# A change to a kernel

A Trainium2 kernel in raw Bass. Each change is traced through the code before it is run; then its result is given, and at the end why.

## The inputs

From the reference program:

~~~python
kernel_name = 'mk_cond_seq_d2_seqx_r8_49dce4'
~~~

The reference program's inputs, by name, type and shape:

~~~text
x: float32 [32, 32, 128]
cond_2048: float32 [32, 256]
mask_BxS_ik0: int32 [32, 32]
L0_cond_ln_g: float32 [128]
L0_cond_ln_b: float32 [128]
L0_cond_ada_w: float32 [384, 256]
L0_cond_ada_b: float32 [384]
L0_cond_in_proj_w: float32 [512, 128]
L0_cond_conv_w: float32 [256, 4]
L0_cond_conv_b: float32 [256]
L0_cond_x_proj_w: float32 [96, 256]
L0_cond_dt_proj_w: float32 [256, 64]
L0_cond_dt_proj_b: float32 [256]
L0_cond_A_log: float32 [256, 16]
L0_cond_D_param: float32 [256]
L0_cond_out_proj_w: float32 [128, 256]
L1_cond_norm_scale: float32 [128]
L1_cond_norm_bias: float32 [128]
L1_cond_Wq: float32 [128, 128]
L1_cond_bq: float32 [128]
L1_cond_Wk: float32 [128, 128]
L1_cond_bk: float32 [128]
L1_cond_Wv: float32 [128, 128]
L1_cond_bv: float32 [128]
L1_cond_film_emb_W: float32 [256, 256]
L1_cond_film_emb_b: float32 [256]
L1_cond_film_norm_scale: float32 [128]
L1_cond_film_norm_bias: float32 [128]
L1_cond_film_out_W: float32 [128, 128]
L1_cond_film_out_b: float32 [128]
~~~

## The kernel

This version passes the check below. Parts that the changes do not touch are left out, as marked.

~~~python
import concourse.bass as bass
from concourse import mybir
from contextlib import ExitStack
B, S, D = 32, 32, 128
DI, N, R, CONV = 256, 16, 64, 4
HEAD = 8
E = 256
EPS = 1e-5
P = 128
HALVES = DI // P
CHUNKS = 2
CB_ = B // CHUNKS
CT = CB_ * S
TILES = CT // P
TB = P // S
KC = E // P
PARTS = 3
BCR = 2 * N
MASKED = -1e30
# ... lines 20 to 31 left out
def mamba_attention_kernel(nc, x, pack_ada, pack_ssm, pack_att, rows, key_rows, mask_row, mask_tok, film_ob, out):
    fp32, bf16, i32 = mybir.dt.float32, mybir.dt.bfloat16, mybir.dt.int32
    ALU, ACT, AX = mybir.AluOpType, mybir.ActivationFunctionType, mybir.AxisListType
    with ExitStack() as ctx:
        def sb(name, shape, dt=fp32):
            return ctx.enter_context(nc.sbuf_tensor(name, shape, dt))
# ... lines 38 to 50 left out
        key_rhs = sb("key_rhs", [2, B * S])
        mask_row_i = sb("mask_row_i", [1, B * S], i32)
        mask_tok_i = sb("mask_tok_i", [P, CHUNKS * TILES], i32)
# ... lines 54 to 58 left out
        def att(name):
            return att_sb[:, at_att[name][0]:at_att[name][1]]
# ... lines 61 to 74 left out
        film_w = att("film_w").rearrange("p (k e) -> p k e", k=KC)
        heads = att("heads")
        bq_row, bv_row, ones_row = (rows_sb[0:1, i * D:(i + 1) * D] for i in range(3))
        cond_s = sb("cond_s", [P, KC, B])
        adas = sb("adas", [P, 3, B])
        ln_tmp = sb("ln_tmp", [P, B])
        ln_mul = sb("ln_mul", [P, B])
        ln_add = sb("ln_add", [P, B])
        films = sb("films", [P, 2, B])
# ... lines 84 to 90 stand in the diff
        sel = sb("sel", [PARTS * BCR, BCR, P], bf16)
        diag_d = sb("diag_d", [P, HALVES, P])
        valid = sb("valid", [P, CHUNKS * TILES])
        half_neg = sb("half_neg", [P, TILES])
        def per_chunk(name, shape, dt=fp32):
# ... lines 96 to 112 stand in the diff
        g = shared("g", [P, HALVES, CT])
        x1 = shared("x1", [P, TILES, D])
        x1b = shared("x1b", [P, TILES, D])
        x1n = shared("x1n", [P, CT])
        k_max = shared("k_max", [P, CB_])
        k_exp = shared("k_exp", [P, CT])
        k_sum = shared("k_sum", [P, CB_])
        k_den = shared("k_den", [P, CB_])
        k_inv = shared("k_inv", [P, CB_])
        k_soft = shared("k_soft", [P, CT])
        q_max = shared("q_max", [P, TILES * D // HEAD])
        q_exp = shared("q_exp", [P, TILES * D])
        q_sum = shared("q_sum", [P, TILES * D // HEAD])
        q_inv = shared("q_inv", [P, TILES * D // HEAD])
        v_sb = shared("v_sb", [P, TILES, D])
# ... lines 128 to 137 stand in the diff
        state = sb("state", [P, RH, HALVES, CT])
        hc = sb("hc", [P, RC, HALVES, CT])
        y_ps = [pb(f"y_ps{h}", [P, CT]) for h in range(HALVES)]
        c_ps = [pb(f"c_ps{i}", [P, CT]) for i in range(2)]
        b_ps = pb("b_ps", [P, CT])
        w0, w1, w2 = (pb(f"w{i}", [P, CT]) for i in range(3))
# ... lines 144 to 150 stand in the diff
            dtu_ready b_mm b_copied drive_ready decay_ready scan_done c_mm hc_ready y_mm
            g_ready proj_mm gated_ready x1_ready x1b_ready stat1 aggr1 var1 rstd1 hat1 hat1_T x1n_ready
            k_mm k_max_ready k_sub_ready k_exp_ready k_sum_ready k_den_ready k_inv_ready k_soft_ready
            q_mm q_max_ready q_sub_ready q_exp_ready q_sum_ready q_inv_ready v_mm v_ready
            q_T q_cm_ready k_T k_big_ready kv_mm kv_ready y1_mm y1_ready
            stat2 aggr2 var2 rstd2 hat2 hat2_T fm_ready fh_ready fs_ready fo_mm res_ready""".split()
        s = {name: sem(name) for name in names}
        def batches(ap):
            return ap.rearrange("p (b t) -> p b t", t=S)
        def over_steps(ap):
            return ap.unsqueeze(2).broadcast_to([P, CB_, S])
# ... lines 162 to 165 left out
        def mine(c):
            return slice(c * CB_, (c + 1) * CB_)
        def tiled(ap):
            return ap.rearrange("p (t e) -> p t e", e=D)
# ... lines 170 to 184 left out
        def _(gp):
            tt, ts = nc.gpsimd.tensor_tensor, nc.gpsimd.tensor_scalar
            def rstd(k, buf, c):
# ... lines 188 to 191 left out
            def drive_step(i):
                c = i // N
                if i % N == 0:
                    gp.wait_ge(s["dtu_ready"], HALVES * (c + 1))
                gp.wait_ge(s["b_copied"], i + 1)
                if i >= RD:
                    gp.wait_ge(s["scan_done"], i - RD + 1)
                tt(drive[:, i % RD, :, :], dtu[c][:, :, :],
                   b_bc[:, i % RB, :].unsqueeze(1).broadcast_to([P, HALVES, CT]), ALU.mult).then_inc(s["drive_ready"], 1)
            nc.gpsimd.memset(half_neg[:, :], -0.5).then_inc(s["cleared"], 1)
            nc.gpsimd.memset(decay[:, :, :, :].rearrange("p r h (b t) -> p (r h b) t", t=S)[:, :, 0:1], 0.0)\
                .then_inc(s["cleared"], 1)
            nc.gpsimd.memset(key_rhs[:, :], 1.0).then_inc(s["cleared"], 1)
            nc.gpsimd.memset(k_big[:, :, :, :], 0.0).then_inc(s["cleared"], 1)
            rstd(0, ln0, 0)
            gp.wait_ge(ssm_in, 16)
            ts(sel[:, :, :], sel_seed.unsqueeze(2).broadcast_to([PARTS * BCR, BCR, P]), 1.0, 0.0, ALU.mult, ALU.add)\
                .then_inc(s["const_gp"], 1)
            for h in range(HALVES):
                ts(diag_d[:, h, :], ident, d_skip[:, h:h + 1], 0.0, ALU.mult, ALU.add).then_inc(s["const_gp"], 1)
            def late_sums(c):
                gp.wait_ge(s["x1_ready"], c + 1)
# ... lines 214 to 241 stand in the diff
            rstd(2, ln2, 1)
        @block.scalar
        def _(act):
            A = nc.scalar.activation
# ... lines 246 to 248 left out
            A(cond_s[:, :, :].rearrange("p k b -> p (k b)"), cond_in, ACT.Silu).then_inc(s["cond_ready"], 1)
            def conv_start(c):
                for h, bank in enumerate((w1, w2)):
                    act.wait_ge(s["x_mm"], HALVES * c + h + 1)
                    A(u[c][:, h, :], bank[:, :], ACT.Identity, bias=conv_b[:, h:h + 1],
                      scale=conv_w[:, h, CONV - 1:CONV]).then_inc(s["conv_first"], 1)
            def silu_u(c):
                for h in range(HALVES):
                    act.wait_ge(s["conv_tap"], HALVES * (CONV - 1) * c + HALVES * (CONV - 2) + h + 1)
                    A(u[c][:, h, :], u[c][:, h, :], ACT.Silu).then_inc(s["u_ready"], 1)
            def silu_z(c, banks):
                for h, bank in enumerate(banks):
                    act.wait_ge(s["z_mm"], HALVES * c + h + 1)
                    A(z_s[c][:, h, :], bank[:, :], ACT.Silu).then_inc(s["z_ready"], 1)
            def copy_dt_rows(c):
                act.wait_ge(s["dtr_mm"], c + 1)
                A(dt_r[c][:, :], w0[0:R, :], ACT.Copy).then_inc(s["dtr_ready"], 1)
# ... lines 266 to 271 stand in the diff
                    A(sp[c][:, h, :], bank[:, :], ACT.Abs, bias=dt_b[:, h:h + 1]).then_inc(s["sp_abs"], 1)
# ... lines 273 to 278 stand in the diff
                    act.wait_ge(s["sp_exp_ready"], HALVES * c + h + 1)
                    A(sp[c][:, h, :], sp[c][:, h, :], ACT.Ln, bias=1.0).then_inc(s["sp_ready"], 1)
            def decays(i):
                c, n = i // N, i % N
                if n == 0:
                    act.wait_ge(s["dt_ready"], HALVES * (c + 1))
                    act.wait_ge(s["a_ready"], 1)
                    act.wait_ge(s["cleared"], 2)
                if i >= RD:
                    act.wait_ge(s["scan_done"], i - RD + 1)
                for h in range(HALVES):
                    A(batches(decay[:, i % RD, h, :])[:, :, 1:S], batches(dt[c][:, h, :])[:, :, 1:S], ACT.Exp,
                      scale=a_neg[:, h * N + n:h * N + n + 1]).then_inc(s["decay_ready"], 1)
            def copy_b(i):
                act.wait_ge(s["b_mm"], i + 1)
                if i >= RB:
                    act.wait_ge(s["drive_ready"], i - RB + 1)
                A(b_bc[:, i % RB, :], b_ps[:, :], ACT.Copy).then_inc(s["b_copied"], 1)
            def x1_affine(c):
# ... lines 298 to 300 left out
                A(x1n[c][:, :], w1[:, :], ACT.Identity, bias=att("norm_b"), scale=att("norm_s"))\
                    .then_inc(s["x1n_ready"], 1)
            def values(c):
                act.wait_ge(s["v_mm"], c + 1)
# ... lines 305 to 313 stand in the diff
                act.wait_ge(s["q_T"], c + 1)
                A(q_cm[c][:, :], w0[:, :], ACT.Copy).then_inc(s["q_cm_ready"], 1)
                act.wait_ge(s["k_T"], c + 1)
                act.wait_ge(s["cleared"], 4)
                if c:
                    act.wait_ge(s["kv_mm"], TILES * c)
                for j in range(TB):
                    A(k_big[j * S:(j + 1) * S, :, j, :], tiled(w2[j * S:(j + 1) * S, :]), ACT.Copy)\
                        .then_inc(s["k_big_ready"], 1)
            def film_silu(c):
                act.wait_ge(s["fh_ready"], c + 1)
# ... lines 325 to 376 stand in the diff
                for t in range(TILES):
                    V.bn_aggr(buf["mv"][c][:, t, :], buf["stats"][c][:, t, :]).then_inc(s[f"aggr{k}"], 1)
                dve.wait_ge(s[f"aggr{k}"], TILES * (c + 1))
                V.tensor_scalar(buf["var"][c][:, :], buf["mv"][c][:, :, 1:2].rearrange("p t o -> p (t o)"), EPS, None,
                                ALU.add).then_inc(s[f"var{k}"], 1)
            def normalise(k, buf, c, src):
                dve.wait_ge(s[f"rstd{k}"], c + 1)
                for t in range(TILES):
                    V.tensor_scalar(buf["hat"][c][:, t, :], src(t), buf["mv"][c][:, t, 0:1], buf["rstd"][c][:, t:t + 1],
                                    ALU.subtract, ALU.mult).then_inc(s[f"hat{k}"], 1)
            def x_tile(c):
                return lambda t: x_sb[:, c * TILES + t, :]
            def adaptive(c):
# ... lines 390 to 400 stand in the diff
                        else:
                            dve.wait_ge(s["conv_tap"], HALVES * ((CONV - 1) * c + back - 2) + h + 1)
                        V.scalar_tensor_tensor(
                            out=batches(u[c][:, h, :])[:, :, back:S], in0=batches(bank[:, :])[:, :, 0:S - back],
# ... lines 405 to 414 stand in the diff
                    V.tensor_copy(bc_parts[c][r, :], bc_rest[c][r, :]).then_inc(s["bc_mid"], 1)
                dve.wait_ge(s["bc_mid"], 2 * (c + 1))
                V.tensor_tensor(bc_parts[c][r, :], bc_rest[c][r, :], bc_parts[c][r, :], ALU.subtract)\
                    .then_inc(s["bc_ready"], 1)
            def relu_dt(c):
                for h, bank in enumerate((w1, w2)):
# ... lines 421 to 431 stand in the diff
                    V.tensor_tensor(dtu[c][:, h, :], dt[c][:, h, :], u[c][:, h, :], ALU.mult).then_inc(s["dtu_ready"], 1)
            def scan(i):
                dve.wait_ge(s["decay_ready"], HALVES * (i + 1))
                dve.wait_ge(s["drive_ready"], i + 1)
                if i >= RH:
                    dve.wait_ge(s["hc_ready"], i - RH + 1)
                V.tensor_tensor_scan(state[:, i % RH, :, :].rearrange("p h t -> p (h t)"),
                                     decay[:, i % RD, :, :].rearrange("p h t -> p (h t)"),
                                     drive[:, i % RD, :, :].rearrange("p h t -> p (h t)"),
                                     0.0, ALU.mult, ALU.add).then_inc(s["scan_done"], 1)
# ... lines 442 to 449 left out
            def gate_z(c):
                dve.wait_ge(s["y_mm"], N * (c + 1))
                dve.wait_ge(s["z_ready"], HALVES * (c + 1))
                for h in range(HALVES):
                    V.tensor_tensor(g[c][:, h, :], y_ps[h][:, :], z_s[c][:, h, :], ALU.mult).then_inc(s["g_ready"], 1)
            def residual(c):
                dve.wait_ge(s["proj_mm"], c + 1)
                dve.wait_ge(s["gate_ready"], 2)
                V.tensor_tensor(x1[c][:, :, :], tiled(w0[:, :]), gate_tok[:, c * TILES:(c + 1) * TILES, :], ALU.mult)\
                    .then_inc(s["gated_ready"], 1)
# ... lines 460 to 467 stand in the diff
                dve.wait_ge(s["k_max_ready"], c + 1)
                V.tensor_tensor(batches(k_exp[c][:, :]), batches(w2[:, :]), over_steps(k_max[c][:, :]), ALU.subtract)\
                    .then_inc(s["k_sub_ready"], 1)
            def queries(c):
                dve.wait_ge(s["q_mm"], c + 1)
                V.tensor_reduce(q_max[c][:, :], in_heads(w0[:, :]), op=ALU.max, axis=AX.X).then_inc(s["q_max_ready"], 1)
# ... lines 474 to 476 left out
            def key_sums(c):
                dve.wait_ge(s["k_exp_ready"], c + 1)
                V.tensor_reduce(k_sum[c][:, :], batches(k_exp[c][:, :]), op=ALU.add, axis=AX.X).then_inc(s["k_sum_ready"], 1)
# ... lines 480 to 490 left out
            def head_blocks(c, tiles):
                if c:
                    dve.wait_ge(s["y1_mm"], c)
                for t in tiles:
                    bank = (w1, w2, w0, w1)[t]
                    dve.wait_ge(s["kv_mm"], TILES * c + t + 1)
                    V.tensor_tensor(kv[:, t, :, :], tiled(bank[:, :]), heads.unsqueeze(1).broadcast_to([P, TB, D]),
                                    ALU.mult).then_inc(s["kv_ready"], 1)
            def attended(c):
                dve.wait_ge(s["y1_mm"], c + 1)
# ... lines 501 to 515 stand in the diff
                V.tensor_tensor(res[c][:, :, :], tiled(w1[:, :]), x1b[c][:, :, :], ALU.add).then_inc(s["res_ready"], 1)
            dve.wait_ge(x_in[0], 16)
            norm_stats(0, ln0, 0, x_tile(0))
            normalise(0, ln0, 0, x_tile(0))
            dve.wait_ge(s["ada_mm"], 1)
            V.tensor_tensor(adas[:, :, :], w1[:, 0:3 * B].rearrange("p (m b) -> p m b", b=B),
                            ada("ada_b").unsqueeze(2).broadcast_to([P, 3, B]), ALU.add).then_inc(s["ada_biased"], 1)
            dve.wait_ge(s["ada_biased"], 1)
            V.tensor_scalar(ln_tmp[:, :], adas[:, 1, :], 1.0, ada("ln_b"), ALU.add, ALU.mult).then_inc(s["ln_tmp_ready"], 1)
            V.tensor_scalar(ln_mul[:, :], adas[:, 1, :], 1.0, ada("ln_g"), ALU.add, ALU.mult).then_inc(s["ln_affine"], 1)
            dve.wait_ge(s["ln_tmp_ready"], 1)
            V.tensor_tensor(ln_add[:, :], ln_tmp[:, :], adas[:, 0, :], ALU.add).then_inc(s["ln_affine"], 1)
            dve.wait_ge(s["ln_affine"], 2)
            adaptive(0)
            conv_taps(0)
# ... lines 531 to 543 stand in the diff
                    .then_inc(s["film_affine"], 1)
                V.tensor_scalar(film_tmp[:, :], films[:, 0, :], 1.0, att("fnorm_b"), ALU.add, ALU.mult)\
# ... lines 546 to 559 stand in the diff
                if n > 0:
                    weigh(i - 1)
                if c == 0 and n == 0:
                    dve.wait_ge(x_in[1], 16)
                    norm_stats(0, ln0, 1, x_tile(1))
                if c == 0 and n == 1:
# ... lines 566 to 608 stand in the diff
            key_sums(1)
# ... lines 610 to 615 stand in the diff
        @block.tensor
        def _(pe):
            mm = nc.tensor.matmul
            def turn(bank, src, done):
                for t in range(TILES):
                    last = nc.tensor.transpose(bank[:, t * P:(t + 1) * P], src(t), ident)
                last.then_inc(done, 1)
            def in_proj(c):
                pe.wait_ge(s["hat0"], TILES * (c + 1))
                if c:
                    pe.wait_ge(s["bc_rest_ready"], c)
# ... lines 627 to 637 left out
            def project_dt(c):
# ... lines 639 to 641 left out
                for h in range(HALVES):
                    last = mm(w0[0:R, :], xp_dt[:, h, :], u[c][:, h, :], start=(h == 0), stop=(h == HALVES - 1))
# ... lines 644 to 650 left out
            def project_bc(c):
                for h in range(HALVES):
                    last = mm(w0[0:PARTS * BCR, :], xp_bc[:, h, :], u[c][:, h, :], start=(h == 0), stop=(h == HALVES - 1))
                last.then_inc(s["bc_mm"], 1)
            def spread_b(i):
                c, n = i // N, i % N
                if n == 0:
                    pe.wait_ge(s["bc_ready"], c + 1)
                if i == 0:
                    pe.wait_ge(s["const_gp"], 1)
                if i >= 1:
                    pe.wait_ge(s["b_copied"], i)
                mm(b_ps[:, :], sel[:, n, :], bc_parts[c][:, :], start=True, stop=True).then_inc(s["b_mm"], 1)
# ... lines 664 to 668 left out
            def skip_term(c):
# ... lines 670 to 674 left out
                for h in range(HALVES):
                    mm(y_ps[h][:, :], diag_d[:, h, :], u[c][:, h, :], start=True, stop=False)
            def sum_states(i):
                n = i % N
                pe.wait_ge(s["hc_ready"], i + 1)
                for h in range(HALVES):
                    last = mm(y_ps[h][:, :], ident, hc[:, i % RC, h, :], start=False, stop=(n == N - 1))
                last.then_inc(s["y_mm"], 1)
# ... lines 683 to 689 stand in the diff
                for t in range(TILES):
                    for h in range(HALVES):
                        last = mm(w0[:, t * D:(t + 1) * D], g[c][:, h, t * P:(t + 1) * P], out_w[:, h, :],
                                  start=(h == 0), stop=(h == HALVES - 1))
                last.then_inc(s["proj_mm"], 1)
# ... lines 695 to 724 stand in the diff
                pe.wait_ge(s["v_ready"], TILES * (c + 1))
                pe.wait_ge(s["k_big_ready"], TB * (c + 1))
                pe.wait_ge(s["q_cm_ready"], c + 1)
                for t in tiles:
                    bank = (w1, w2, w0, w1)[t]
                    if t == 3:
                        pe.wait_ge(s["kv_ready"], TILES * c + 1)
                    mm(bank[:, :], v_sb[c][:, t, :], k_big[:, t, :, :].rearrange("p j e -> p (j e)"),
                       start=True, stop=True).then_inc(s["kv_mm"], 1)
            def attend(c):
                for t in range(TILES):
                    pe.wait_ge(s["kv_ready"], TILES * c + max(t + 1, 2))
                    for j in range(TB):
                        last = mm(w2[j * S:(j + 1) * S, t * D:(t + 1) * D],
                                  q_cm[c][:, (t * TB + j) * S:(t * TB + j + 1) * S], kv[:, t, j, :],
                                  start=True, stop=True, tile_position=(0, j * S))
                last.then_inc(s["y1_mm"], 1)
            def turn_y(c):
                pe.wait_ge(s["hat2"], TILES * (c + 1))
                turn(w0, lambda t: ln2["hat"][c][:, t, :], s["hat2_T"])
            def film_out(c):
                pe.wait_ge(s["fs_ready"], c + 1)
                for t in range(TILES):
                    last = mm(w1[:, t * D:(t + 1) * D], fh[c][:, t * P:(t + 1) * P], att("fo_w"), start=True, stop=True)
# ... lines 749 to 765 stand in the diff
                for k in range(KC):
                    last = mm(w1[:, m * B:(m + 1) * B], ada_w[:, k, m * D:(m + 1) * D], cond_s[:, k, :],
                              start=(k == 0), stop=(k == KC - 1))
            last.then_inc(s["ada_mm"], 1)
            pe.wait_ge(ssm_in, 16)
            in_proj(0)
            pe.wait_ge(s["ada_biased"], 1)
# ... lines 773 to 782 stand in the diff
                c, n = i // N, i % N
                if i + 1 < CHUNKS * N:
# ... lines 785 to 790 left out
                    sum_states(i - 1)
                if c == 0 and n == 2:
# ... lines 793 to 835 stand in the diff
            film_out(1)
def kernel(**inputs):
# ... lines 838 to 883 left out
~~~

## The check

Each version is built for the chip and then run in the instruction-level simulator with its race detector on. The run must end, and the outputs must be finite and agree with the reference within bounds. A version can fail by a data race, a semaphore race, a deadlock, NaN or inf, wrong values, a read of memory that it has not written, or a refusal by the build. The simulator fills memory that was never written with NaN and refuses most reads of bytes that still belong to an earlier tile.

## Change 1, to the kernel above

~~~diff
--- before.py
+++ after.py
@@ -84,7 +84,6 @@
         film_tmp = sb("film_tmp", [P, B])
         film_mul = sb("film_mul", [P, B])
         film_add = sb("film_add", [P, B])
-        gate_x = sb("gate_x", [P, B * S])
         gate_tok = sb("gate_tok", [P, CHUNKS * TILES, D])
         a_exp = sb("a_exp", [P, HALVES * N])
         a_neg = sb("a_neg", [P, HALVES * N])
@@ -96,17 +95,17 @@
             return [sb(f"{name}{c}", shape, dt) for c in range(CHUNKS)]
         def shared(name, shape, dt=fp32):
             return [sb(name, shape, dt)] * CHUNKS
-        def norm_buffers(name, per_chunk):
-            return {"stats": per_chunk(name + "_stats", [P, TILES, 6]), "mv": per_chunk(name + "_mv", [P, TILES, 2]),
-                    "var": per_chunk(name + "_var", [P, TILES]), "rstd": per_chunk(name + "_rstd", [P, TILES]),
-                    "hat": per_chunk(name + "_hat", [P, TILES, D])}
-        ln0, ln1, ln2 = norm_buffers("ln0", per_chunk), norm_buffers("ln1", shared), norm_buffers("ln2", shared)
-        xn = per_chunk("xn", [P, CT])
+        def norm_buffers(name):
+            return {"stats": shared(name + "_stats", [P, TILES, 6]), "mv": shared(name + "_mv", [P, TILES, 2]),
+                    "var": shared(name + "_var", [P, TILES]), "rstd": shared(name + "_rstd", [P, TILES]),
+                    "hat": shared(name + "_hat", [P, TILES, D])}
+        ln0, ln1, ln2 = norm_buffers("ln0"), norm_buffers("ln1"), norm_buffers("ln2")
+        xn = shared("xn", [P, CT])
         u = per_chunk("u", [P, HALVES, CT])
         z_s = per_chunk("z_s", [P, HALVES, CT])
         bc_parts = per_chunk("bc_parts", [PARTS * BCR, CT], bf16)
-        bc_rest = per_chunk("bc_rest", [PARTS * BCR, CT])
-        dt_r = per_chunk("dt_r", [R, CT])
+        bc_rest = shared("bc_rest", [PARTS * BCR, CT])
+        dt_r = shared("dt_r", [R, CT])
         sp = shared("sp", [P, HALVES, CT])
         dt = per_chunk("dt", [P, HALVES, CT])
         dtu = per_chunk("dtu", [P, HALVES, CT])
@@ -128,10 +127,12 @@
         q_cm = shared("q_cm", [P, CT])
         k_big = sb("k_big", [P, TILES, TB, D])
         kv = sb("kv", [P, TILES, TB, D])
+        gate_x = kv[:, 0:2, :, :].rearrange("p t j e -> p (t j e)")
         y1 = shared("y1", [P, TILES, D])
         fh = shared("fh", [P, CT])
         res = per_chunk("res", [P, TILES, D])
-        RD, RB, RH, RC = 3, 3, 3, 3
+        RD, RB, RH, RC = 4, 5, 3, 3
+        LEAD = 2
         decay = sb("decay", [P, RD, HALVES, CT])
         b_bc = sb("b_bc", [P, RB, CT])
         drive = sb("drive", [P, RD, HALVES, CT])
@@ -144,7 +145,7 @@
         x_in = [sem(f"x_in{c}") for c in range(CHUNKS)]
         ada_in, ssm_in, att_in, row_in, mask_in, out_done = (
             sem(n) for n in ("ada_in", "ssm_in", "att_in", "row_in", "mask_in", "out_done"))
-        names = """cleared const_gp cond_ready ada_mm ada_biased ln_tmp_ready ln_affine gate_spread gate_mm gate_ready film_mm
+        names = """cleared const_gp cond_ready ada_mm ada_biased ln_tmp_ready ln_affine gate_spread gate_mm gate_ready mask_neg film_mm
             film_biased film_affine a_exp_ready a_ready mask_ready
             stat0 aggr0 var0 rstd0 hat0 hat0_T xg_ready xn_ready x_mm z_mm conv_first conv_tap u_ready z_ready
             bc_mm bc_top bc_rest_ready bc_mid bc_ready dtr_mm dtr_ready dt_mm sp_abs sp_relu sp_exp_ready sp_ready dt_ready
@@ -214,28 +215,51 @@
                 gp.wait_ge(row_in, 48)
                 tt(x1b[c][:, :, :], x1[c][:, :, :], film_ob_bc[:, :].unsqueeze(1).broadcast_to([P, TILES, D]),
                    ALU.add).then_inc(s["x1b_ready"], 1)
+            def adaptive_shift(c):
+                gp.wait_ge(s["xg_ready"], c + 1)
+                gp.wait_ge(s["ln_affine"], 2)
+                tt(batches(xn[c][:, :]), batches(xn[c][:, :]), over_steps(ln_add[:, mine(c)]), ALU.add)\
+                    .then_inc(s["xn_ready"], 1)
+            def film_shift(c):
+                gp.wait_ge(s["fm_ready"], c + 1)
+                gp.wait_ge(s["film_affine"], 3)
+                tt(batches(fh[c][:, :]), batches(fh[c][:, :]), over_steps(film_add[:, mine(c)]), ALU.add)\
+                    .then_inc(s["fh_ready"], 1)
             def soft_keys(c):
                 gp.wait_ge(s["k_inv_ready"], c + 1)
                 tt(batches(k_soft[c][:, :]), batches(k_exp[c][:, :]), over_steps(k_inv[c][:, :]), ALU.mult)\
                     .then_inc(s["k_soft_ready"], 1)
+            gp.wait_ge(s["ada_biased"], 1)
+            ts(gate_x.rearrange("p (b t) -> p b t", t=S), adas[:, 2, :].unsqueeze(2).broadcast_to([P, B, S]), 1.0, 0.0,
+               ALU.mult, ALU.add).then_inc(s["gate_spread"], 1)
             gp.dma_start(rows_sb[:, :], rows).then_inc(row_in, 16)
             gp.dma_start(key_lhs[:, :], key_rows).then_inc(row_in, 16)
             gp.dma_start(film_ob_bc[:, :], film_ob.partition_broadcast(P)).then_inc(row_in, 16)
-            drive_step(0)
+            gp.wait_ge(mask_in, 32)
+            ts(key_rhs[0:1, :], mask_row_i[:, :], 1.0, MASKED, ALU.is_equal, ALU.mult).then_inc(s["mask_ready"], 1)
+            ts(valid[:, :], mask_tok_i[:, :], 1.0, -1.0, ALU.is_equal, ALU.mult).then_inc(s["mask_neg"], 1)
+            gp.wait_ge(s["mask_neg"], 1)
+            ts(valid[:, :], valid[:, :], 1.0, 1.0, ALU.mult, ALU.add).then_inc(s["mask_ready"], 1)
+            for i in range(LEAD):
+                drive_step(i)
             for i in range(CHUNKS * N):
                 c, n = i // N, i % N
-                if i + 1 < CHUNKS * N:
-                    drive_step(i + 1)
+                if i + LEAD < CHUNKS * N:
+                    drive_step(i + LEAD)
                 if c == 0 and n == 0:
                     rstd(0, ln0, 1)
-                if c == 1 and n == 2:
+                if c == 0 and n == 2:
+                    adaptive_shift(1)
+                if c == 1 and n == 3:
                     rstd(1, ln1, 0)
-                if c == 1 and n == 6:
+                if c == 1 and n == 8:
                     soft_keys(0)
-                if c == 1 and n == 8:
+                if c == 1 and n == 9:
                     late_sums(0)
-                if c == 1 and n == 12:
+                if c == 1 and n == 13:
                     rstd(2, ln2, 0)
+                if c == 1 and n == 14:
+                    film_shift(0)
             rstd(1, ln1, 1)
             soft_keys(1)
             late_sums(1)
@@ -266,6 +290,11 @@
             def top_bc(c):
                 act.wait_ge(s["bc_mm"], c + 1)
                 A(bc_parts[c][:, :], w0[0:PARTS * BCR, :], ACT.Copy).then_inc(s["bc_top"], 1)
+            def copy_gates():
+                for c in range(CHUNKS):
+                    act.wait_ge(s["gate_mm"], c + 1)
+                    A(gate_tok[:, c * TILES:(c + 1) * TILES, :], tiled(c_ps[c][:, :]), ACT.Copy)\
+                        .then_inc(s["gate_ready"], 1)
             def softplus(c):
                 for h, bank in enumerate((w1, w2)):
                     act.wait_ge(s["dt_mm"], HALVES * c + h + 1)
@@ -273,6 +302,7 @@
                     if c:
                         A(dt[c][:, h, :], bank[:, :], ACT.Relu, bias=dt_b[:, h:h + 1]).then_inc(s["sp_relu"], 1)
                 act.wait_ge(s["sp_abs"], HALVES * (c + 1))
+            def softplus_end(c):
                 for h in range(HALVES):
                     A(sp[c][:, h, :], sp[c][:, h, :], ACT.Exp, scale=-1.0).then_inc(s["sp_exp_ready"], 1)
                 for h in range(HALVES):
@@ -305,9 +335,10 @@
                 for t in range(TILES):
                     A(v_sb[c][:, t, :], tiled(w1[:, :])[:, t, :], ACT.Copy, scale=valid[:, c * TILES + t:c * TILES + t + 1])\
                         .then_inc(s["v_ready"], 1)
-            def soft_exps(c):
+            def key_exp(c):
                 act.wait_ge(s["k_sub_ready"], c + 1)
                 A(k_exp[c][:, :], k_exp[c][:, :], ACT.Exp).then_inc(s["k_exp_ready"], 1)
+            def query_exp(c):
                 act.wait_ge(s["q_sub_ready"], c + 1)
                 A(q_exp[c][:, :], q_exp[c][:, :], ACT.Exp).then_inc(s["q_exp_ready"], 1)
             def turned(c):
@@ -325,52 +356,63 @@
                 A(fh[c][:, :], fh[c][:, :], ACT.Silu).then_inc(s["fs_ready"], 1)
             conv_start(0)
             silu_z(0, y_ps)
+            copy_gates()
             silu_u(0)
             copy_dt_rows(0)
             nc.scalar.preload_act_table_set("natural_log_exp_and_others")
             A(a_exp[:, :], a_log, ACT.Exp).then_inc(s["a_exp_ready"], 1)
             softplus(0)
+            softplus_end(0)
             top_bc(0)
-            decays(0)
-            copy_b(0)
-            copy_b(1)
+            for i in range(3):
+                copy_b(i)
+                if i < LEAD:
+                    decays(i)
             for i in range(CHUNKS * N):
                 c, n = i // N, i % N
-                if i + 2 < CHUNKS * N:
-                    copy_b(i + 2)
-                if i + 1 < CHUNKS * N:
-                    decays(i + 1)
+                if i + 3 < CHUNKS * N:
+                    copy_b(i + 3)
+                if i + LEAD < CHUNKS * N:
+                    decays(i + LEAD)
                 if c == 0 and n == 3:
                     conv_start(1)
-                if c == 0 and n == 6:
+                if c == 0 and n == 7:
+                    silu_u(1)
                     silu_z(1, (w0, w1))
-                    silu_u(1)
                     nc.scalar.preload_act_table_set("natural_log_exp_and_others")
-                if c == 0 and n == 7:
+                if c == 0 and n == 8:
                     copy_dt_rows(1)
-                if c == 0 and n == 8:
+                if c == 0 and n == 9:
                     softplus(1)
-                if c == 0 and n == 9:
+                if c == 0 and n == 10:
+                    softplus_end(1)
+                if c == 0 and n == 11:
                     top_bc(1)
-                if c == 1 and n == 3:
+                if c == 1 and n == 4:
                     x1_affine(0)
-                if c == 1 and n == 5:
+                if c == 1 and n == 6:
+                    key_exp(0)
+                if c == 1 and n == 7:
+                    query_exp(0)
+                if c == 1 and n == 8:
                     values(0)
-                    soft_exps(0)
-                if c == 1 and n == 7:
+                if c == 1 and n == 9:
                     turned(0)
-                if c == 1 and n == 14:
+                if c == 1 and n == 15:
                     film_silu(0)
                     nc.scalar.preload_act_table_set("natural_log_exp_and_others")
             x1_affine(1)
+            key_exp(1)
+            query_exp(1)
             values(1)
-            soft_exps(1)
             turned(1)
             film_silu(1)
         @block.vector
         def _(dve):
             V = nc.vector
             def norm_stats(k, buf, c, src):
+                if k:
+                    dve.wait_ge(s[("", "x1_ready", "y1_ready")[k]], c + 1)
                 for t in range(TILES):
                     V.bn_stats(buf["stats"][c][:, t, :], src(t)).then_inc(s[f"stat{k}"], 1)
                 dve.wait_ge(s[f"stat{k}"], TILES * (c + 1))
@@ -390,11 +432,12 @@
                 dve.wait_ge(s["hat0_T"], c + 1)
                 V.tensor_tensor(batches(xn[c][:, :]), batches(w0[:, :]), over_steps(ln_mul[:, mine(c)]), ALU.mult)\
                     .then_inc(s["xg_ready"], 1)
-                dve.wait_ge(s["xg_ready"], c + 1)
-                V.tensor_tensor(batches(xn[c][:, :]), batches(xn[c][:, :]), over_steps(ln_add[:, mine(c)]), ALU.add)\
-                    .then_inc(s["xn_ready"], 1)
-            def conv_taps(c):
-                for back in range(1, CONV):
+                if c == 0:
+                    dve.wait_ge(s["xg_ready"], c + 1)
+                    V.tensor_tensor(batches(xn[c][:, :]), batches(xn[c][:, :]), over_steps(ln_add[:, mine(c)]), ALU.add)\
+                        .then_inc(s["xn_ready"], 1)
+            def conv_taps(c, backs=range(1, CONV)):
+                for back in backs:
                     for h, bank in enumerate((w1, w2)):
                         if back == 1:
                             dve.wait_ge(s["conv_first"], HALVES * c + h + 1)
@@ -405,10 +448,11 @@
                             scalar=conv_w[:, h, CONV - 1 - back:CONV - back],
                             in1=batches(u[c][:, h, :])[:, :, back:S], op0=ALU.mult, op1=ALU.add)\
                             .then_inc(s["conv_tap"], 1)
-            def split_bc(c):
+            def rest_bc(c):
                 dve.wait_ge(s["bc_top"], c + 1)
                 V.tensor_tensor(bc_rest[c][:, :], w0[0:PARTS * BCR, :], bc_parts[c][:, :], ALU.subtract)\
                     .then_inc(s["bc_rest_ready"], 1)
+            def split_bc(c):
                 dve.wait_ge(s["bc_rest_ready"], c + 1)
                 for part in range(1, PARTS):
                     r = slice(part * BCR, (part + 1) * BCR)
@@ -421,11 +465,12 @@
                     dve.wait_ge(s["sp_abs"], HALVES * c + h + 1)
                     V.tensor_scalar(dt[c][:, h, :], bank[:, :], dt_b[:, h:h + 1], 0.0, ALU.add, ALU.max)\
                         .then_inc(s["sp_relu"], 1)
-            def steps(c):
+            def steps_dt(c):
                 dve.wait_ge(s["sp_relu"], HALVES * (c + 1))
                 for h in range(HALVES):
                     dve.wait_ge(s["sp_ready"], HALVES * c + h + 1)
                     V.tensor_tensor(dt[c][:, h, :], sp[c][:, h, :], dt[c][:, h, :], ALU.add).then_inc(s["dt_ready"], 1)
+            def steps_dtu(c):
                 dve.wait_ge(s["u_ready"], HALVES * (c + 1))
                 for h in range(HALVES):
                     dve.wait_ge(s["dt_ready"], HALVES * c + h + 1)
@@ -460,8 +505,6 @@
                 dve.wait_ge(s["gated_ready"], c + 1)
                 V.tensor_tensor(x1[c][:, :, :], x1[c][:, :, :], x_sb[:, c * TILES:(c + 1) * TILES, :], ALU.add)\
                     .then_inc(s["x1_ready"], 1)
-                dve.wait_ge(s["x1_ready"], c + 1)
-                norm_stats(1, ln1, c, lambda t: x1[c][:, t, :])
             def keys(c):
                 dve.wait_ge(s["k_mm"], c + 1)
                 V.tensor_reduce(k_max[c][:, :], batches(w2[:, :]), op=ALU.max, axis=AX.X).then_inc(s["k_max_ready"], 1)
@@ -501,15 +544,14 @@
                 dve.wait_ge(s["q_inv_ready"], c + 1)
                 V.tensor_tensor(in_heads(y1[c][:, :, :].rearrange("p t e -> p (t e)")), in_heads(w2[:, :]),
                                 over_head(q_inv[c][:, :]), ALU.mult).then_inc(s["y1_ready"], 1)
-                dve.wait_ge(s["y1_ready"], c + 1)
-                norm_stats(2, ln2, c, lambda t: y1[c][:, t, :])
             def film(c):
                 dve.wait_ge(s["hat2_T"], c + 1)
                 V.tensor_tensor(batches(fh[c][:, :]), batches(w0[:, :]), over_steps(film_mul[:, mine(c)]), ALU.mult)\
                     .then_inc(s["fm_ready"], 1)
-                dve.wait_ge(s["fm_ready"], c + 1)
-                V.tensor_tensor(batches(fh[c][:, :]), batches(fh[c][:, :]), over_steps(film_add[:, mine(c)]), ALU.add)\
-                    .then_inc(s["fh_ready"], 1)
+                if c:
+                    dve.wait_ge(s["fm_ready"], c + 1)
+                    V.tensor_tensor(batches(fh[c][:, :]), batches(fh[c][:, :]), over_steps(film_add[:, mine(c)]), ALU.add)\
+                        .then_inc(s["fh_ready"], 1)
             def finish(c):
                 dve.wait_ge(s["fo_mm"], c + 1)
                 dve.wait_ge(s["x1b_ready"], c + 1)
@@ -531,13 +573,13 @@
             dve.wait_ge(s["a_exp_ready"], 1)
             V.tensor_scalar(a_neg[:, :], a_exp[:, :], -1.0, None, ALU.mult).then_inc(s["a_ready"], 1)
             relu_dt(0)
-            steps(0)
+            steps_dt(0)
+            steps_dtu(0)
+            rest_bc(0)
             split_bc(0)
-            def second_constants():
-                V.tensor_copy(gate_x[:, :].rearrange("p (b t) -> p b t", t=S),
-                              adas[:, 2, :].unsqueeze(2).broadcast_to([P, B, S])).then_inc(s["gate_spread"], 1)
+            def film_constants():
                 dve.wait_ge(s["film_mm"], 1)
-                V.tensor_tensor(films[:, :, :], w0[:, 0:2 * B].rearrange("p (m b) -> p m b", b=B),
+                V.tensor_tensor(films[:, :, :], w1[:, 0:2 * B].rearrange("p (m b) -> p m b", b=B),
                                 att("film_b").unsqueeze(2).broadcast_to([P, 2, B]), ALU.add).then_inc(s["film_biased"], 1)
                 dve.wait_ge(s["film_biased"], 1)
                 V.tensor_scalar(film_mul[:, :], films[:, 0, :], 1.0, att("fnorm_s"), ALU.add, ALU.mult)\
@@ -546,14 +588,6 @@
                     .then_inc(s["film_affine"], 1)
                 dve.wait_ge(s["film_affine"], 2)
                 V.tensor_tensor(film_add[:, :], film_tmp[:, :], films[:, 1, :], ALU.add).then_inc(s["film_affine"], 1)
-                dve.wait_ge(mask_in, 32)
-                dve.wait_ge(s["cleared"], 3)
-                V.tensor_scalar(key_rhs[0:1, :], mask_row_i[:, :], 1.0, MASKED, ALU.is_equal, ALU.mult)\
-                    .then_inc(s["mask_ready"], 1)
-                V.tensor_scalar(valid[:, :], mask_tok_i[:, :], 1.0, None, ALU.not_equal).then_inc(s["mask_ready"], 1)
-            def gates(c, bank):
-                dve.wait_ge(s["gate_mm"], c + 1)
-                V.tensor_copy(gate_tok[:, c * TILES:(c + 1) * TILES, :], tiled(bank[:, :])).then_inc(s["gate_ready"], 1)
             for i in range(CHUNKS * N):
                 c, n = i // N, i % N
                 scan(i)
@@ -566,43 +600,48 @@
                     normalise(0, ln0, 1, x_tile(1))
                 if c == 0 and n == 2:
                     adaptive(1)
-                if c == 0 and n == 4:
-                    conv_taps(1)
+                if c == 0 and 4 <= n < 4 + CONV - 1:
+                    conv_taps(1, (n - 3,))
                 if c == 0 and n == 10:
+                    film_constants()
+                if c == 0 and n == 11:
+                    rest_bc(1)
+                if c == 0 and n == 12:
                     split_bc(1)
-                    steps(1)
-                if c == 0 and n == 12:
-                    second_constants()
+                    steps_dt(1)
                 if c == 0 and n == 13:
-                    gates(0, w1)
-                    gates(1, w2)
+                    steps_dtu(1)
                 if c == 1 and n == 0:
                     weigh(i - 1)
                     gate_z(0)
                 if c == 1 and n == 2:
                     residual(0)
                 if c == 1 and n == 3:
+                    norm_stats(1, ln1, 0, lambda t: x1[0][:, t, :])
+                if c == 1 and n == 4:
                     normalise(1, ln1, 0, lambda t: x1[0][:, t, :])
-                if c == 1 and n == 5:
+                if c == 1 and n == 6:
                     keys(0)
+                if c == 1 and n == 7:
                     queries(0)
-                if c == 1 and n == 6:
                     key_sums(0)
+                if c == 1 and n == 8:
                     query_sums(0)
-                if c == 1 and n == 9:
-                    head_blocks(0, (0, 1, 2))
                 if c == 1 and n == 10:
-                    head_blocks(0, (3,))
-                if c == 1 and n == 12:
+                    head_blocks(0, (0, 1))
+                if c == 1 and n == 11:
+                    head_blocks(0, (2, 3))
+                if c == 1 and n == 13:
                     attended(0)
-                if c == 1 and n == 13:
+                    norm_stats(2, ln2, 0, lambda t: y1[0][:, t, :])
+                if c == 1 and n == 14:
                     normalise(2, ln2, 0, lambda t: y1[0][:, t, :])
-                if c == 1 and n == 14:
                     film(0)
             weigh(CHUNKS * N - 1)
+            gate_z(1)
             finish(0)
-            gate_z(1)
             residual(1)
+            norm_stats(1, ln1, 1, lambda t: x1[1][:, t, :])
             normalise(1, ln1, 1, lambda t: x1[1][:, t, :])
             keys(1)
             queries(1)
@@ -610,6 +649,7 @@
             query_sums(1)
             head_blocks(1, range(TILES))
             attended(1)
+            norm_stats(2, ln2, 1, lambda t: y1[1][:, t, :])
             normalise(2, ln2, 1, lambda t: y1[1][:, t, :])
             film(1)
             finish(1)
@@ -683,7 +723,7 @@
             def out_proj(c):
                 pe.wait_ge(s["g_ready"], HALVES * (c + 1))
                 if c == 0:
-                    pe.wait_ge(s["film_biased"], 1)
+                    pe.wait_ge(s["bc_rest_ready"], CHUNKS)
                     pe.wait_ge(att_in, 16)
                 else:
                     pe.wait_ge(s["fm_ready"], c)
@@ -695,30 +735,33 @@
             def turn_x1(c):
                 pe.wait_ge(s["hat1"], TILES * (c + 1))
                 if c == 0:
-                    pe.wait_ge(s["gate_ready"], 1)
+                    pe.wait_ge(s["film_biased"], 1)
                 else:
                     pe.wait_ge(s["res_ready"], c)
                 turn(w1, lambda t: ln1["hat"][c][:, t, :], s["hat1_T"])
-            def qkv(c):
-                pe.wait_ge(s["x1n_ready"], c + 1)
+            def key_proj(c):
                 pe.wait_ge(row_in, 48)
                 pe.wait_ge(s["mask_ready"], 2)
-                if c == 0:
-                    pe.wait_ge(s["gate_ready"], 2)
-                else:
+                if c:
                     pe.wait_ge(s["y1_ready"], c)
                 mm(w2[:, :], key_lhs[:, :], key_rhs[:, c * CT:(c + 1) * CT], start=True, stop=False)
+                pe.wait_ge(s["x1n_ready"], c + 1)
                 mm(w2[:, :], att("wk"), x1n[c][:, :], start=False, stop=True).then_inc(s["k_mm"], 1)
+            def token_proj(c, bank, bias, weight, done):
+                for t in range(TILES):
+                    o = bank[:, t * D:(t + 1) * D]
+                    mm(o, ones_row, bias, start=True, stop=False)
+                    last = mm(o, x1n[c][:, t * P:(t + 1) * P], att(weight), start=False, stop=True)
+                last.then_inc(done, 1)
+            def query_proj(c):
                 pe.wait_ge(s["gated_ready"], c + 1)
-                for bank, bias, weight, done in ((w0, bq_row, "wq", "q_mm"), (w1, bv_row, "wv", "v_mm")):
-                    for t in range(TILES):
-                        o = bank[:, t * D:(t + 1) * D]
-                        mm(o, ones_row, bias, start=True, stop=False)
-                        last = mm(o, x1n[c][:, t * P:(t + 1) * P], att(weight), start=False, stop=True)
-                    last.then_inc(s[done], 1)
-            def turn_qk(c):
+                token_proj(c, w0, bq_row, "wq", s["q_mm"])
+            def value_proj(c):
+                token_proj(c, w1, bv_row, "wv", s["v_mm"])
+            def turn_q(c):
                 pe.wait_ge(s["q_exp_ready"], c + 1)
                 turn(w0, lambda t: q_exp[c][:, t * P:(t + 1) * P], s["q_T"])
+            def turn_k(c):
                 pe.wait_ge(s["k_soft_ready"], c + 1)
                 turn(w2, lambda t: k_soft[c][:, t * P:(t + 1) * P], s["k_T"])
             def key_values(c, tiles):
@@ -749,17 +792,16 @@
                 last.then_inc(s["fo_mm"], 1)
             def film_factors():
                 pe.wait_ge(att_in, 16)
-                pe.wait_ge(s["bc_rest_ready"], CHUNKS)
+                pe.wait_ge(s["sp_relu"], HALVES * CHUNKS)
                 for m in range(2):
                     for k in range(KC):
-                        last = mm(w0[:, m * B:(m + 1) * B], film_w[:, k, m * D:(m + 1) * D], cond_s[:, k, :],
+                        last = mm(w1[:, m * B:(m + 1) * B], film_w[:, k, m * D:(m + 1) * D], cond_s[:, k, :],
                                   start=(k == 0), stop=(k == KC - 1))
                 last.then_inc(s["film_mm"], 1)
             def turn_gate():
                 pe.wait_ge(s["gate_spread"], 1)
-                pe.wait_ge(s["sp_relu"], HALVES * CHUNKS)
-                for c, bank in enumerate((w1, w2)):
-                    turn(bank, lambda t: gate_x[:, c * CT + t * P:c * CT + (t + 1) * P], s["gate_mm"])
+                for c in range(CHUNKS):
+                    turn(c_ps[c], lambda t: gate_x[:, c * CT + t * P:c * CT + (t + 1) * P], s["gate_mm"])
             pe.wait_ge(ada_in, 16)
             pe.wait_ge(s["cond_ready"], 1)
             for m in range(3):
@@ -773,10 +815,11 @@
             in_proj_x(0)
             in_proj_z(0, 0, y_ps[0])
             in_proj_z(0, 1, y_ps[1])
+            turn_gate()
             project_dt(0)
             dt_proj(0)
             project_bc(0)
-            for i in range(3):
+            for i in range(4):
                 spread_b(i)
             spread_c(0)
             for i in range(CHUNKS * N):
@@ -793,43 +836,51 @@
                     in_proj(1)
                 if c == 0 and n == 3:
                     in_proj_x(1)
+                if c == 0 and n == 4:
                     in_proj_z(1, 0, w0)
-                if c == 0 and n == 5:
+                if c == 0 and n == 7:
                     in_proj_z(1, 1, w1)
-                if c == 0 and n == 7:
                     project_dt(1)
                 if c == 0 and n == 8:
                     dt_proj(1)
                 if c == 0 and n == 9:
+                    film_factors()
+                if c == 0 and n == 10:
                     project_bc(1)
-                if c == 0 and n == 12:
-                    film_factors()
-                    turn_gate()
                 if c == 1 and n == 1:
                     out_proj(0)
-                if c == 1 and n == 3:
+                if c == 1 and n == 4:
                     turn_x1(0)
-                if c == 1 and n == 4:
-                    qkv(0)
+                if c == 1 and n == 5:
+                    key_proj(0)
+                if c == 1 and n == 6:
+                    query_proj(0)
                 if c == 1 and n == 7:
-                    turn_qk(0)
+                    value_proj(0)
                 if c == 1 and n == 8:
-                    key_values(0, (0, 1, 2))
+                    turn_q(0)
                 if c == 1 and n == 9:
+                    turn_k(0)
+                    key_values(0, (0, 1))
+                if c == 1 and n == 10:
+                    key_values(0, (2,))
+                if c == 1 and n == 11:
                     key_values(0, (3,))
-                if c == 1 and n == 11:
+                if c == 1 and n == 12:
                     attend(0)
-                if c == 1 and n == 13:
+                if c == 1 and n == 14:
                     turn_y(0)
-                if c == 1 and n == 15:
-                    film_out(0)
-                if i + 3 < CHUNKS * N:
-                    spread_b(i + 3)
+                if i + 4 < CHUNKS * N:
+                    spread_b(i + 4)
             sum_states(CHUNKS * N - 1)
+            film_out(0)
             out_proj(1)
             turn_x1(1)
-            qkv(1)
-            turn_qk(1)
+            key_proj(1)
+            query_proj(1)
+            value_proj(1)
+            turn_q(1)
+            turn_k(1)
             key_values(1, range(TILES))
             attend(1)
             turn_y(1)
~~~

### Trace

1. Hunks in order.
   - `gate_x` becomes a view of `kv[:, 0:2]`.
   - ln0 buffers, `xn`, `bc_rest` and `dt_r` become shared. RD goes 3 to 4, RB 3 to 5, and LEAD is 2.
   - Semaphore `mask_neg` is added.
   - Gpsimd takes over the gate spread, the mask work, `adaptive_shift` and `film_shift`, with a new drive lead.
   - Scalar gets `copy_gates`, a split softplus, split exps, `silu_u(1)` before `silu_z(1)`, and new slots.
   - Vector gets split `adaptive`, taps, `rest_bc`, `steps_dt`/`steps_dtu` and norm_stats calls. It loses the gate and mask work.
   - Tensor moves the film factors to w1 and the gates to c_ps, splits qkv, and moves to a 4-deep `spread_b`.

2. Space. Here CT=512, TILES=4, TB=4. Saved per partition: gate_x 4096; ln0 96+32+16+16+2048=2208; xn, bc_rest and dt_r 2048 each. That sums to 12448. Added: decay 4096, drive 4096, b_bc 2×2048, or 12288. The net is 160 bytes less, so a kernel that fitted still fits.

3. Is the alias the right size, and is it ordered? `kv[:, 0:2]` holds 2·4·128=1024 elements, equal to B·S, and is contiguous. Gpsimd writes it after `ada_biased`, and `gate_spread` gates the transposes. The first kv write is `head_blocks(0)`, behind `kv_mm` ≥ 1. That increment comes from a matmul after the gate transposes, and the Trainium skill (TensorE page) states that matmuls complete in program order. The old readers are therefore finished.

4. c_ps reuse. `turn_gate` fills c_ps[0] and c_ps[1]; scalar copies both before `silu_u(0)` and `top_bc(0)`. Could `spread_c(0)` overwrite an unread gate? Its own lines are left out, but PE has already passed `spread_b(0)`, which waits `bc_ready` ≥ 1. That follows `bc_top`, posted by scalar after the gate copies on its FIFO. `spread_b(3)` also waits `b_copied` ≥ 3. The order holds.

5. Mask on gpsimd. The old `cleared` ≥ 3 wait is gone. Is the write of `key_rhs[0:1]` ordered after the memset? Gpsimd memsets key_rhs, then runs `rstd(0, ln0, 0)`. Vector waits `rstd0` ≥ 1 in `normalise` before posting `ada_biased`, and gpsimd waits `ada_biased` before the mask work. The chain passes through another engine and back, and both writes of partition 0 belong to the same core. Then valid = (-1 if equal) + 1, which is the old not_equal; the `mask_neg` wait covers its RAW. `mask_ready` reaches 2, as `key_proj` wants. All operands are in SBUF, legal for gpsimd.

6. ln0 shared.
   - `normalise(0,...,1)` rewrites hat. `adaptive(0)` waited `hat0_T` ≥ 1 earlier on vector, so the transposes are done.
   - Gpsimd rewrites rstd after `var0` ≥ 2, posted after vector's normalise of chunk 0.
   - var is rewritten after vector saw `rstd0` ≥ 1.
   - xn is rewritten after `hat0_T` ≥ 2, behind PE's reads for chunk 0.
   - dt_r is rewritten after `dtr_mm` ≥ 2, behind `dt_proj(0)`.
   - bc_rest is rewritten after `bc_top` ≥ 2, behind PE's wait for `bc_ready` ≥ 1 for chunk 0.

7. Rings.
   - Prologue: scalar does b0, d0, b1, d1, b2; PE spreads 0..3, and `spread_b(3)` needs `b_copied` 3, given by b2. Gpsimd drives 0 and 1.
   - i=0: copy_b(3), decays(2), drive 2, `spread_b(4)` waits 4.
   - i=9: copy_b(12) waits `b_mm` 13 (PE end of 8) and `drive_ready` 8; decays(11) waits `scan_done` 8; drive 11 waits the same.
   - i=28: copy_b(31) and `spread_b` stop. i=29: decays(31) and drive 31, with `scan_done` 28.
   - Slots i%4 and i%5 match their guards. Nothing waits on a later trip.

8. Chunk 1 preparation, checked for cycles.
   - `in_proj(1)` and vector's `adaptive(1)` at n=2 feed gpsimd's n=2 shift, whose `xn_ready` reaches 2. Scans 3 and 4 already have their drives.
   - Taps run backs 1, 2, 3 at n=4, 5, 6; the last counts are 11 and 12, as `silu_u(1)` waits.
   - PE z half 1 into w1 at n=7 follows `sum_states(6)`, waiting `hc_ready` 7. Vector posts that after the n=6 taps, so w1 is free whatever the left-out wait is.

9. The swap at scalar n=7 is delicate: `silu_u(1)` now precedes `silu_z(1, (w0, w1))`. `project_dt(1)` writes w0[0:64] right after z. If it waited only on `u_ready`, it could collide with the scalar read of w0. Its three waiting lines (639 to 641) are left out; three lines leave room for a conditional `z_ready` wait, but do not show one. `dt_proj(1)` on w1 follows the dt row copy, which scalar issues after both z reads. The w0 case stays an unseen line, not a printed fault.

10. n=9 to 13.
    - `film_factors` writes w1 after `sp_relu` ≥ 4; scalar's last Relu at n=9 follows both Abs reads, so w1 and w2 are free. From PE, scalar 9 needs nothing later than PE 8.
    - Vector n=10 reads w1 and posts `film_biased`, which `turn_x1(0)` awaits. `project_bc(1)` at 10, `top_bc(1)` at 11, `rest_bc(1)` at 11 and `split_bc(1)` at 12 follow.
    - PE 12 end waits `bc_ready` 2 for `spread_b(16)`. Vector 12 needs only earlier scans.
    - decays(16) at scalar 14 needs `dt_ready` 4 from vector 12; drive 16 at gpsimd 14 needs `dtu_ready` 4 from vector 13. No cycle.

11. Chunk 1 slots.
    - `out_proj(0)` waits `bc_rest_ready` 2, so w0 is read out. norm_stats at 3, normalise 4, turn_x1 4, affine 4, key_proj 5, keys and key_exp 6, query_proj 6, queries 7, value_proj 7, soft_keys 8, turn_q 8, turn_k and turned 9: each wait is met at the same or an earlier trip.
    - w2 for `key_proj(0)` is free by `sp_relu` 4 on the PE queue. Bank t=0 waits `v_ready`, t=1 `k_big_ready`, t=2 `q_cm_ready`, t=3 `kv_ready` ≥ 1.
    - `attend` at 12 waits `kv_ready` 2 up to 4, then attended 13, rstd 13, turn_y and film 14, shift 14, silu 15.

12. Tail. PE: sum_states(31), film_out(0), out_proj(1). Vector: weigh, `gate_z(1)` (`y_mm` 32), `finish(0)` (`fo_mm` 1), residual(1). `finish(0)` waits `x1b_ready` 1, so x1 may be overwritten. `late_sums(1)` waits `x1_ready` 2, after `finish(0)` read x1b. `film(1)` writes fh after `fo_mm`. For c=1 vector adds film_add itself, and gpsimd only for c=0, so `fh_ready` counts 1, 2; `xn_ready` is split the other way and also totals 2. The tail's scalar order, key_exp, query_exp, values, matches PE's.

13. Weighing. No printed line gives a fault. The riskiest printed access is the gate alias in kv, closed by `dve.wait_ge(s["kv_mm"], TILES * c + t + 1)`. What remains is the left-out guard of `project_dt(1)` on w0; if it fails, a race would come first. The forecast is a pass.

Verdict before the run: it passes the check (chance of passing: 82 in 100).

### Result

The version passed the check.

## Why change 1 passed

A near version deadlocked:

~~~text
DeadlockException: Deadlock detected!
simulate(): machine quiescent with 19 timeline(s) still parked — deadlock:
  Core 0: DVE waits for PE, PE waits for DVE.
  Core 0: DVE is stuck at I-668 (TensorTensor, kernel.py:582): film_mm (Sem119) is 0 and must be >= 1. PE I-1179 (Matmult, kernel.py:798) would add 1, but comes 7 instructions after I-1170, where PE is stuck.
  Core 0: PE is stuck at I-1170 (Matmult, kernel.py:708): hc_ready (Sem159) is 8 and must be >= 9. DVE I-681 (TensorTensor, kernel.py:492) would add 1, but comes 7 instructions after I-668, where DVE is stuck; 23 more instructions would add to it.
[cut]
~~~

From that version to this one:

~~~diff
--- before.py
+++ after.py
@@ -603,5 +603,5 @@
                 if c == 0 and 4 <= n < 4 + CONV - 1:
                     conv_taps(1, (n - 3,))
-                if c == 0 and n == 8:
+                if c == 0 and n == 10:
                     film_constants()
                 if c == 0 and n == 11:
@@ -844,8 +844,8 @@
                 if c == 0 and n == 8:
                     dt_proj(1)
+                if c == 0 and n == 9:
+                    film_factors()
                 if c == 0 and n == 10:
                     project_bc(1)
-                if c == 0 and n == 9:
-                    film_factors()
                 if c == 1 and n == 1:
                     out_proj(0)
~~~

The place that decided between the two versions is the loop between PE and DVE over the film factors. At trip 9 PE issues `sum_states(i - 1)`, that is `sum_states(8)`, which waits `pe.wait_ge(s["hc_ready"], i + 1)`, so 9. Only then does it issue `film_factors()`. DVE posts that ninth `hc_ready` in `weigh(8)`, at its own trip 9.

`film_constants` begins with `dve.wait_ge(s["film_mm"], 1)`. Under `if c == 0 and n == 10:` it comes after `weigh(8)`, so PE passes and posts `film_mm`. The matmuls also wait `sp_relu` ≥ 4, which scalar completes at trip 9 from `dt_proj(1)` at PE trip 8, so that chain needs nothing from DVE trip 10.

The near version called `film_constants()` at `n == 8`. DVE then parked at I-668 with `film_mm` 0, and PE parked at I-1170 with `hc_ready` 8, needing 9. The 8 are `weigh(0)` to `weigh(7)`; I-681, the missing `weigh(8)`, lay behind I-668. The deciding rule comes from the code and the message: a wait on an engine's queue must not stand before the increment that the producer of its own semaphore needs first.

On a chip. No chip run of this version is shown, and a pass in the simulator leaves that open.

The trace in hindsight. The forecast was right. Step 10 came nearest: it set vector n=10 against `film_factors` and closed on "No cycle", but never counted `hc_ready` 9 for `sum_states(8)` against `weigh(8)`, so the real risk was not closed there.

Step 10, "Vector 12 needs only earlier scans", is false. Scan 12 waits `decay_ready` ≥ 26 and `drive_ready` ≥ 13, and `steps_dt(1)` waits `sp_relu` ≥ 4 and `sp_ready` 3 and 4, from scalar and gpsimd.

Step 9 rested partly on left-out lines; step 4 named the left-out lines of `spread_c(0)` but closed its question with printed waits. The pass settles step 9's doubt over `project_dt(1)` and w0 for the simulator.

To carry over. When a consumer block and its producer block are moved to chosen trips of two software-pipelined engine loops, write down the waits the producer's engine meets before it posts the consumer's semaphore, and check that whatever each of them needs from the consumer's engine, directly or through another engine, is posted before the consumer's own wait.
